# A change to a kernel

A Trainium2 kernel in raw Bass. Each change is traced through the code before it is run; then its result is given, and at the end why.

## The inputs

From the reference program:

~~~python
kernel_name = 'mk_gnn_ffn_d4_gnn_r32_7aec33'
~~~

The reference program's inputs, by name, type and shape:

~~~text
x: float32 [3125, 256]
src: int32 [53125]
dst: int32 [53125]
edge_attr_3: float32 [53125, 3]
edge_weight: float32 [53125]
L0_gnn_W_neigh: float32 [256, 256]
L0_gnn_W_self: float32 [256, 256]
L0_gnn_b_self: float32 [256]
L0_ffn_attention_mask: float32 [8, 1, 1, 128]
L0_ffn_wr: float32 [256, 1]
L0_ffn_br: float32 [1]
L0_ffn_w1: float32 [256, 1024]
L0_ffn_b1: float32 [1024]
L0_ffn_w2: float32 [1024, 256]
L0_ffn_b2: float32 [256]
L1_gnn_W: float32 [256, 256]
L1_gnn_a_src: float32 [8, 32]
L1_gnn_a_dst: float32 [8, 32]
L1_gnn_edge_W: float32 [256, 3]
L1_gnn_edge_b: float32 [256]
L1_gnn_bias: float32 [256]
L1_ffn_gate_w: float32 [256, 8]
L1_ffn_gate_b: float32 [8]
L1_ffn_w1: float32 [8, 256, 1024]
L1_ffn_b1: float32 [8, 1024]
L1_ffn_w2: float32 [8, 1024, 256]
L1_ffn_b2: float32 [8, 256]
L2_gnn_weight_l: float32 [256, 256]
L2_gnn_bias_l: float32 [256]
L2_gnn_weight_r: float32 [256, 256]
L2_gnn_bias_r: float32 [256]
L2_ffn_gamma: float32 [256]
L2_ffn_beta: float32 [256]
L2_ffn_Wr: float32 [256, 8]
L2_ffn_br: float32 [8]
L2_ffn_W1: float32 [8, 256, 512]
L2_ffn_b1: float32 [8, 512]
L2_ffn_W2: float32 [8, 512, 256]
L2_ffn_b2: float32 [8, 256]
L3_gnn_W1: float32 [256, 128]
L3_gnn_b1: float32 [128]
L3_gnn_W2: float32 [128, 256]
L3_gnn_b2: float32 [256]
L3_ffn_W1: float32 [256, 1024]
L3_ffn_b1: float32 [1024]
L3_ffn_Wg: float32 [1024, 8]
L3_ffn_bg: float32 [8]
L3_ffn_Wd: float32 [8, 1024, 256]
L3_ffn_bd: float32 [8, 256]
~~~

## The kernel

This version passes the check below. Parts that the changes do not touch are left out, as marked.

~~~python
import concourse.bass as bass
from concourse import mybir
from concourse.bass import ds
from contextlib import ExitStack
F32, I32, U32 = mybir.dt.float32, mybir.dt.int32, mybir.dt.uint32
ALU, ACT, AX = mybir.AluOpType, mybir.ActivationFunctionType, mybir.AxisListType
P = 128
NODES, D = 3125, 256
EDGES = 53125
NT = 26
ROWS = NT * P
FULL = NODES // P
REST = NODES - FULL * P
ET = 416
# ... lines 15 to 20 left out
LANES = 4
BF16 = mybir.dt.bfloat16
ST = 25
# ... lines 24 to 32 stand in the diff
    def sb(name, shape, dt=F32):
        return stack.enter_context(nc.sbuf_tensor(g.tag + name, shape, dt))
    g.x = sb("x_nodes", [P, NT, D])
    g.xn = sb("xn_nodes", [P, NT, D])
# ... lines 37 to 43 left out
    g.base = sb("pair_base", [1, ET // 2], I32)
    g.ident = sb("identity", [P, P])
    g.iota = sb("iota_row", [P, 2 * P])
    g.ones = sb("ones", [P, P])
    g.node_id = sb("node_id", [P, NT])
    g.eps = sb("eps", [P, 1])
# ... lines 50 to 61 stand in the diff
    with ExitStack() as stack:
        sem = lambda n: nc.alloc_semaphore(g.tag + n)
        x_cleared, idx_loaded = sem("x_cleared"), sem("idx_loaded")
# ... lines 65 to 67 left out
        win_sum, step = sem("win_sum"), sem("window_step")
        wi = stack.enter_context(nc.sbuf_tensor(g.tag + "window_tile", [1, ET], I32))
        df = stack.enter_context(nc.sbuf_tensor(g.tag + "dst_f", [P, ET], F32))
        first = stack.enter_context(nc.sbuf_tensor(g.tag + "pair_first", [1, ET // 2, 2], F32))
# ... lines 72 to 82 left out
        def _(pool):
            nc.gpsimd.memset(g.ident[:, :], 0.0).then_inc(ident0, 1)
            nc.gpsimd.iota(g.iota[:, :], [[1, 2 * P]], base=0, channel_multiplier=0,
                           allow_small_or_imprecise_dtypes=True).then_inc(consts, 1)
            nc.gpsimd.iota(g.node_id[:, :], [[P, NT]], base=0, channel_multiplier=1,
                           allow_small_or_imprecise_dtypes=True).then_inc(consts, 1)
            pool.wait_ge(ident0, 1)
            nc.gpsimd.affine_select(out=g.ident[:, :], in_=g.ident[:, :], compare_op=ALU.not_equal, fill=1.0,
                                    base=0, pattern=[[-1, P]], channel_multiplier=1).then_inc(consts, 1)
        @block.vector
        def _(dve):
# ... lines 94 to 101 left out
            nc.vector.tensor_scalar(g.base[:, :].unsqueeze(2), of_pair(g.dstc[0:1, :]), ROWS - 2 * P, None, ALU.min).then_inc(step, 1)
            dve.wait_ge(win, 1)
            nc.vector.tensor_scalar(first[:, :, :], of_pair(df[0:1, :]).to_broadcast([1, ET // 2, 2]), float(ROWS - 2 * P), None, ALU.min).then_inc(win, 1)
# ... lines 105 to 107 left out
            nc.vector.tensor_tensor(g.local[:, 0:ET], df[:, :], g.ps[0][:, 0:ET], ALU.subtract).then_inc(step, 1)
            dve.wait_ge(step, 4)
        @block.tensor
        def _(pe):
            pe.wait_ge(win, 2)
            pe.wait_ge(consts, 7)
            nc.tensor.matmul(g.ps[0][:, 0:ET], g.ones[0:1, :], first[0:1, :, :].rearrange("o p k -> o (p k)"), start=True, stop=True).then_inc(win_sum, 1)
def landed(eng, lanes, t):
    eng.wait_ge(lanes[t % LANES], 16 * (t // LANES + 1))
def place_counts(nc, g, pool, lo, hi):
    for t in range(lo, hi):
        if t >= LANES:
            landed(pool, g.counts_in, t - LANES)
        nc.gpsimd.indirect_dma_start(g.counts, bass.IndirectOffsetOnAxis(ap=g.cell[:, t:t + 1].bitcast(U32), axis=0),
                                     g.repeats[:, t:t + 1], None).then_inc(g.counts_in[t % LANES], 16)
def place_weights(nc, g, pool, lo, hi):
    for t in range(lo, hi):
        if t >= LANES:
            landed(pool, g.weights_in, t - LANES)
        nc.gpsimd.indirect_dma_start(g.weights, bass.IndirectOffsetOnAxis(ap=g.share_cell[:, t:t + 1].bitcast(U32), axis=0),
                                     g.shares[:, t:t + 1], None).then_inc(g.weights_in[t % LANES], 16)
def place_weights_beside(nc, g, pool, lo, hi, signal, first, steps):
    for t in range(lo, hi):
        pool.wait_ge(signal, first + (t - lo) * steps // (hi - lo))
        place_weights(nc, g, pool, t, t + 1)
def layer_norm(nc, g, table, meanwhile=None, arrived=None):
    with ExitStack() as stack:
# ... lines 135 to 239 left out
def project(nc, g, name, weights, bias, width, stage, finish, chunks=2, meanwhile=None):
# ... lines 241 to 321 left out
def load_weights(nc, g, name, pairs):
    with ExitStack() as stack:
        loaded = nc.alloc_semaphore(g.tag + name + "_loaded")
# ... lines 325 to 330 left out
def loads(nc, g, name, pairs):
    loaded = nc.alloc_semaphore(g.tag + name + "_loaded")
# ... lines 333 to 343 left out
        for lo, hi, piece in zip(g.x_cuts, g.x_cuts[1:], g.x_in):
# ... lines 345 to 349 left out
        sb = lambda n, s: stack.enter_context(nc.sbuf_tensor(g.tag + n, s, F32))
# ... lines 351 to 355 left out
G0 = 8
NG0 = ET // G0
KEYS = 1
def layer0_sums(nc, g, a, table, w_self, b_self, inv):
    key_bytes = nc.dram_tensor("key_bytes", (3, ET * P), BF16).ap()
    with ExitStack() as stack:
        sem = lambda n: nc.alloc_semaphore(g.tag + "sum_" + n)
        sb = lambda n, s, d=F32: stack.enter_context(nc.sbuf_tensor(g.tag + "sum_" + n, s, d))
        gathered = [sem(f"gathered{u}") for u in range(U)]
        key_in = [sem(f"key_in{k}") for k in range(2)]
        zeroed, weights_in, shared = sem("weights_zeroed"), sem("weights_in"), sem("shared")
        cleared, negated, far, hot, summed, added, rows_in_, row_key, stored, step, numbered, last_seen, lined, spread, ones_cast = (sem(n) for n in (
# ... lines 368 to 380 stand in the diff
        high_i = sb("high_i", [P, ET], I32)
        xnt = g.acc[:, :, :].rearrange("p t d -> p (t d)").rearrange("p (c n) -> p c n", c=2)
        block = stack.enter_context(nc.Block(g.tag + "sum_edges"))
# ... lines 384 to 386 left out
        def _(sp):
            sp.dma_start(ri[:, 0, :], a.src_row.rearrange("(k n) -> k n", n=4 * P)).then_inc(rows_in_, 16)
            sp.dma_start(edge_w[:, :], a.edge_weight_cols).then_inc(weights_in, 16)
            sp.dma_start(ri[:, 1, :], a.dst_row[1:1 + ET * P].rearrange("(k n) -> k n", n=4 * P)).then_inc(rows_in_, 16)
            sp.wait_ge(row_key, 8)
# ... lines 392 to 400 stand in the diff
                    if k >= 2:
                        sp.wait_ge(spread, 2 * KEYS * (k - 1))
                    sp.dma_start(key_line[:, k % 2, :], key_bytes[:, c * G0 * P:(c + KEYS) * G0 * P]).then_inc(key_in[k % 2], 16)
                if c >= 2:
# ... lines 405 to 417 stand in the diff
                nc.gpsimd.indirect_dma_start(rows[:, t % U, :], None, table,
                                             bass.IndirectOffsetOnAxis(ap=g.srcc[:, t:t + 1].bitcast(U32), axis=0)).then_inc(gathered[t % U], 16)
# ... lines 420 to 432 stand in the diff
                k = c // KEYS
                if c == 0 and h == 0:
                    pe.wait_ge(ones_cast, 1)
# ... lines 436 to 442 stand in the diff
                if n >= 1:
                    pe.wait_ge(used, n)
                for c in range(2):
                    last = nc.tensor.transpose(g.ps[5][:, c * P:(c + 1) * P], g.xn[:, n, c * P:(c + 1) * P], g.ident[:, :])
                last.then_inc(turned, 1)
            def own_product(n):
                pe.wait_ge(lifted, n + 1)
# ... lines 450 to 454 left out
            nc.tensor.matmul(g.ps[7][:, 0:ET], pick_last[:, :], dstf[:, :], start=True, stop=True).then_inc(last_seen, 1)
# ... lines 456 to 479 left out
        def _(act):
            def far_from(p):
                if p >= 2:
                    act.wait_ge(hot, p - 1)
                for k in range(2):
                    at = slice(k * P, P + 2 * k * P)
# ... lines 486 to 503 left out
        def _(dve):
            base = [nc.vector.alloc_register(g.tag + f"sum_base{u}") for u in range(REGS)]
            nc.vector.tensor_scalar(minus_local[:, :], g.local[:, 0:ET], -1.0, None, ALU.mult).then_inc(negated, 1)
            nc.vector.memset(addends[:, :, 0:1], 1.0).then_inc(step, 1)
            nc.vector.tensor_copy(pick_last[:, :], g.ident[:, P - 1:P].to_broadcast([P, P])).then_inc(step, 1)
            nc.vector.tensor_copy(srcf[:, :], g.srcc[:, 0:ET]).then_inc(step, 1)
            nc.vector.tensor_copy(dstf[:, :], g.dstc[:, :]).then_inc(step, 1)
            nc.vector.memset(ones3[:, :], 1.0).then_inc(ones_cast, 1)
            dve.wait_ge(rows_in_, 32)
            nc.vector.tensor_scalar(ri[:, 2, :], ri[:, 1, :], 4, None, ALU.logical_shift_right).then_inc(row_key, 1)
            nc.vector.tensor_scalar(ri[:, 3, :], ri[:, 1, :], 15, 4, ALU.bitwise_and, ALU.logical_shift_left).then_inc(row_key, 1)
            nc.vector.tensor_scalar(ri[:, 4, :], ri[:, 0, :], 8, None, ALU.logical_shift_right).then_inc(row_key, 1)
            nc.vector.tensor_scalar(ri[:, 5, :], ri[:, 0, :], 255, None, ALU.bitwise_and).then_inc(row_key, 1)
            dve.wait_ge(row_key, 4)
            nc.vector.tensor_tensor(ri[:, 3, :], ri[:, 3, :], ri[:, 4, :], ALU.add).then_inc(row_key, 1)
            nc.vector.tensor_scalar(byte[:, 0, :], ri[:, 2, :], 65536.0, None, ALU.mult).then_inc(row_key, 1)
            nc.vector.tensor_copy(byte[:, 2, :], ri[:, 5, :]).then_inc(row_key, 1)
            dve.wait_ge(row_key, 7)
            nc.vector.tensor_scalar(byte[:, 1, :], ri[:, 3, :], 256.0, None, ALU.mult).then_inc(row_key, 1)
# ... lines 523 to 534 stand in the diff
            nc.vector.tensor_tensor(own[:, :], own[:, :], low[:, :], ALU.mult).then_inc(step, 1)
            nc.vector.tensor_copy(high[:, :], high_i[:, :]).then_inc(step, 1)
            dve.wait_ge(step, 12)
            nc.vector.tensor_tensor(own[:, :], own[:, :], dstf[:, :], ALU.add).then_inc(step, 1)
            nc.vector.scalar_tensor_tensor(out=low[:, :], in0=high[:, :], scalar=-float(P), in1=dstf[:, :], op0=ALU.mult, op1=ALU.add).then_inc(step, 1)
            dve.wait_ge(step, 14)
            nc.vector.scalar_tensor_tensor(out=low_cell[:, :], in0=srcf[:, :], scalar=float(CELLS), in1=own[:, :], op0=ALU.mult, op1=ALU.add).then_inc(step, 1)
            dve.wait_ge(step, 15)
            nc.vector.scalar_tensor_tensor(out=own[:, :], in0=own[:, :], scalar=float(SRC), in1=srcf[:, :], op0=ALU.mult, op1=ALU.add).then_inc(step, 1)
            dve.wait_ge(step, 16)
            nc.vector.tensor_copy(g.cell[:, :], low_cell[:, :]).then_inc(step, 1)
            nc.vector.tensor_copy(g.share_cell[:, :], own[:, :]).then_inc(step, 1)
            dve.wait_ge(weights_in, 16)
            part = lambda k: addends[:, :, k:k + 1].rearrange("p t o -> p (t o)")
            nc.vector.tensor_copy(part(1), edge_w[:, :]).then_inc(step, 1)
            dve.wait_ge(step, 19)
            nc.vector.tensor_tensor(left[:, :], edge_w[:, :], part(1), ALU.subtract).then_inc(step, 1)
            dve.wait_ge(step, 20)
            nc.vector.tensor_copy(part(2), left[:, :]).then_inc(step, 1)
            dve.wait_ge(step, 21)
            nc.vector.tensor_tensor(part(3), left[:, :], part(2), ALU.subtract).then_inc(step, 1)
            dve.wait_ge(step, 22)
            dve.wait_ge(cleared, 2)
            def match(c, part):
                s, cols = c % 2, lambda v: v[:, c * G0:(c + 1) * G0].unsqueeze(2)
                if part in (0, 2):
                    h = part // 2
# ... lines 562 to 569 stand in the diff
                else:
                    nc.vector.tensor_tensor(high_hot[:, s, :, :], g.iota[:, 0:NT].unsqueeze(1).to_broadcast([P, G0, NT]),
                                            cols(high).to_broadcast([P, G0, NT]), ALU.is_equal).then_inc(matched, 1)
            def share(c):
                dve.wait_ge(counted, c + 1)
                at, cols = 4 * G0 * (c % 2), slice(c * G0, (c + 1) * G0)
                sums = g.ps[4][:, at:at + 4 * G0].rearrange("p (t k) -> p t k", k=4)
                nc.vector.tensor_reduce(g.shares[:, cols], sums[:, :, 1:4], AX.X, ALU.add).then_inc(shared, 1)
                nc.vector.scalar_tensor_tensor(out=g.repeats[:, cols].unsqueeze(2), in0=dstf[:, cols].unsqueeze(2), scalar=float(NODES), in1=sums[:, :, 0:1],
                                               op0=ALU.is_lt, op1=ALU.mult).then_inc(shared, 1)
            for t in range(ET):
                if t % (2 * REGS) == 0:
                    n = min(REGS, (ET - t) // 2)
                    nc.vector.reg_load(base[0:n], g.base[0:1, t // 2:t // 2 + n])
                if t % G0 in (1, 4, 5, 6):
# ... lines 585 to 607 left out
def layer0_neighbours(nc, g, w_neigh, inv):
    with ExitStack() as stack:
        product, added = nc.alloc_semaphore(g.tag + "nb_product"), nc.alloc_semaphore(g.tag + "nb_added")
# ... lines 611 to 692 left out
def layer0_ffn(nc, g, a, table):
    scratch = nc.dram_tensor("score_scratch", (ROWS,), F32).ap()
    with ExitStack() as stack:
        sb = lambda n, s: stack.enter_context(nc.sbuf_tensor(g.tag + n, s, F32))
# ... lines 697 to 699 left out
        weights = [(wr[:, :], across(a.l0f_wr)), (br[:, :], across(a.l0f_br)), (w1[:, :, :], rows_in(a.l0f_w1)),
# ... lines 701 to 703 left out
        with ExitStack() as s2:
# ... lines 705 to 707 left out
            above, ahead, same = (s2.enter_context(nc.sbuf_tensor(g.tag + n, [P, NT], F32)) for n in ("above", "ahead", "same"))
            junk = s2.enter_context(nc.sbuf_tensor(g.tag + "rank_junk", [P, 3, ROWS], F32))
            before = s2.enter_context(nc.sbuf_tensor(g.tag + "before", [P, P], F32))
# ... lines 711 to 848 left out
        sb = lambda n, s, d=F32: stack.enter_context(nc.sbuf_tensor(g.tag + n, s, d))
# ... lines 850 to 854 left out
def gat_features(nc, g, a, htable, kept, alpha, dst_chunks, bias):
    parts = nc.dram_tensor("attr_parts", (3, 3 * ET * P), BF16).ap()
    w_parts = nc.dram_tensor("edge_w_parts", (3, 4, D), BF16).ap()
    with ExitStack() as stack:
        sb = lambda n, s, d=F32: stack.enter_context(nc.sbuf_tensor(g.tag + n, s, d))
# ... lines 860 to 1037 left out
        sb = lambda n, s, d=F32: stack.enter_context(nc.sbuf_tensor(g.tag + "s_" + n, s, d))
# ... lines 1039 to 1157 left out
def edge_softmax(nc, g, alpha, dst):
    BIG = 1e30
    by_chunk = alpha[:, :, :].rearrange("p (c i) h -> p i c h", c=CH)
    with ExitStack() as stack:
        sem = lambda n: nc.alloc_semaphore(g.tag + "m_" + n)
        sb = lambda n, s, d=F32: stack.enter_context(nc.sbuf_tensor(g.tag + n, s, d))
        turned, placed, step, diff, ends, wide, expd, shared, back, home, breaks, barred, scanned, opened = (sem(n) for n in (
            "turned", "placed", "step", "diff", "ends", "wide", "exp", "shared", "back", "home", "breaks", "barred", "scanned", "opened"))
# ... lines 1166 to 1169 left out
        dist, same, before = sb("dist", [P, P], I32), sb("same_head", [P, P], I32), sb("chunk_mask", [P, 2, P])
        cand, cand2, carry, same_f, dist_f = sb("cand", [P, 2, P]), sb("cand2", [P, 2, P]), sb("carry", [P, 2]), sb("same_f", [P, P]), sb("dist_f", [P, P])
        goes_on = sb("goes_on", [P, 2, P])
        blank, zeroed = sem("blank"), [sem(f"counts_zeroed{k}") for k in range(LANES)]
# ... lines 1174 to 1238 left out
        def _(dve):
# ... lines 1240 to 1268 left out
            at = lambda r: g.ps[5][:, r * P:(r + 1) * P]
# ... lines 1270 to 1306 left out
def weighted_sum(nc, g, kept, weight, bias):
    with ExitStack() as stack:
        sem = lambda n: nc.alloc_semaphore(g.tag + "w_" + n)
        sb = lambda n, s, d=F32: stack.enter_context(nc.sbuf_tensor(g.tag + "w_" + n, s, d))
# ... lines 1311 to 1348 left out
        def _(act):
            def far_from(p):
                if p >= 2:
                    act.wait_ge(hot, p - 1)
                for k in range(2):
                    at = slice(k * P, P + 2 * k * P)
# ... lines 1355 to 1366 left out
        def _(dve):
            base = [nc.vector.alloc_register(g.tag + f"base{u}") for u in range(REGS)]
# ... lines 1369 to 1402 left out
def route(nc, g, name, logits, picks, capacity, slots, r, src, table, place=None):
    with ExitStack() as stack:
        sem = lambda n: nc.alloc_semaphore(g.tag + name + n)
        sb = lambda n, s, d=F32: stack.enter_context(nc.sbuf_tensor(g.tag + name + n, s, d))
        step, masks, counted, shifted, expd, table_stored, sorted_hot, scaled_hot, inverted, idled = (sem(n) for n in (
            "_step", "_masks", "_counted", "_shifted", "_exp", "_table_stored", "_sorted_hot", "_scaled_hot", "_inverted", "_idled"))
        T, S = r.tiles, 5 if r.weighs else 2
        room = g.acct[:, :, :].rearrange("p c n -> p (c n)").bitcast(BF16)
        piece = lambda k, lo, w: room[:, (k * (P + S * T) + lo) * NT:(k * (P + S * T) + lo + w) * NT].rearrange("p (t n) -> p t n", t=NT)
# ... lines 1412 to 1414 left out
        parts, weight_left = sb("_parts", [P, 3, NT], BF16), sb("_weight_left", [P, NT])
# ... lines 1416 to 1418 left out
        best, first = [sb(f"_best{k}", [P, NT]) for k in range(2)], sb("_first", [P, NT])
        pick = [sb(f"_pick{k}", wide) for k in range(picks)]
        tmp, rest, every, cum, totals, incl = sb("_tmp", wide), sb("_rest", wide), sb("_every", wide), sb("_cum", wide), sb("_totals", wide), sb("_incl", wide)
        zeros, ni, nf, ends = sb("_zeros", [P, NT]), sb("_ni", [P, E], I32), sb("_nf", [P, E]), sb("_ends", [P, E])
# ... lines 1423 to 1469 left out
        def _(dve):
# ... lines 1471 to 1477 left out
            left = logits
            for k in range(picks):
# ... lines 1480 to 1484 left out
                if k + 1 < picks:
                    done(nc.vector.scalar_tensor_tensor(out=rest[:, :, :], in0=pick[k][:, :, :], scalar=-1e30, in1=left[:, :, :],
                                                        op0=ALU.mult, op1=ALU.add))
                    left = rest
# ... lines 1489 to 1580 left out
    sb = lambda n, s, d=F32: stack.enter_context(nc.sbuf_tensor(g.tag + name + n, s, d))
# ... lines 1582 to 1592 left out
    return nc.gpsimd.indirect_dma_start(rows, None, table, bass.IndirectOffsetOnAxis(ap=r.take[:, t:t + 1].bitcast(U32), axis=0))
def put_rows(nc, r, y, t):
    return nc.gpsimd.indirect_dma_start(r.back, bass.IndirectOffsetOnAxis(ap=r.put[:, t:t + 1].bitcast(U32), axis=0), y, None)
# ... lines 1596 to 1633 left out
def norm_gate(nc, g, name, wg, pairs, bias, logits, out, zeros, clears, g_cols=None, b_cols=None, start=None, place=None):
# ... lines 1635 to 1637 left out
    with ExitStack() as stack:
# ... lines 1639 to 1644 left out
        sb = lambda n, sh: stack.enter_context(nc.sbuf_tensor(g.tag + name + n, sh, F32))
# ... lines 1646 to 1747 left out
        def _(dve):
# ... lines 1749 to 1776 left out
            first = 2 if twice else 1
# ... lines 1778 to 1791 left out
def layer1_ffn(nc, g, a, table):
    with ExitStack() as stack:
        sb = lambda n, s, d=F32: stack.enter_context(nc.sbuf_tensor(g.tag + n, s, d))
        wg, bg, logits = sb("gate_w", [P, 2, E]), sb("gate_b", [1, E]), sb("logits", [P, NT, E])
        r = new_route(nc, g, stack, "sw", 1, E * SLOTS, weighs=True)
        with ExitStack() as s2:
            zeros = s2.enter_context(nc.sbuf_tensor(g.tag + "zero_rows", [P, 8 * D], F32))
# ... lines 1799 to 1943 left out
def layer2_ffn(nc, g, a, table):
    with ExitStack() as stack:
        sb = lambda n, s, d=F32: stack.enter_context(nc.sbuf_tensor(g.tag + n, s, d))
# ... lines 1947 to 1953 left out
        weights = ([(w1[:, c, :].rearrange("p (e h) -> p e h", e=E), by_expert(a.l2f_w1, c)) for c in range(2)]
# ... lines 1955 to 1967 left out
        with ExitStack() as s2:
# ... lines 1969 to 1992 left out
            def _(pe):
                own = [nc.tensor.alloc_register(g.tag + f"owner{s}") for s in range(2)]
# ... lines 1995 to 2063 left out
            def _(dve):
                own = [nc.vector.alloc_register(g.tag + f"dve_owner{s}") for s in range(2)]
# ... lines 2066 to 2103 left out
def layer3_ffn(nc, g, a, table):
    NF = H3 // P
    half = H3 // 2
    hidden_rows = nc.dram_tensor("hidden_rows", (NODES, H3), F32).ap()
    with ExitStack() as stack:
        sb = lambda n, s, d=F32: stack.enter_context(nc.sbuf_tensor(g.tag + n, s, d))
        r = new_route(nc, g, stack, "top", 1, T3 * P)
        w1, b1, wd, bd = sb("w1", [P, 2, H3]), sb("b1", [P, NF]), sb("wd", [P, NF, E * D]), g.acc[:, :, :].rearrange("p t d -> p (t d)")[:, 0:E * D]
        with ExitStack() as s1:
            sb1 = lambda n, s: s1.enter_context(nc.sbuf_tensor(g.tag + n, s, F32))
            wg, bg, logits = sb1("wg", [P, NF, E]), sb1("bg", [P, E]), sb1("logits", [P, NT, E])
            weights = [(w1[:, :, :], rows_in(a.l3f_w1)), (b1[:, :], a.l3f_b1_cols), (wg[:, :, :], rows_in(a.l3f_wg)), (bg[:, :], a.l3f_bg.to_broadcast([P, E]))]
            with ExitStack() as s2:
                sem = lambda n: nc.alloc_semaphore(g.tag + "g_" + n)
                xnt = g.acct
                G, NI, COL = 2 * P, ROWS // (2 * P), 32
# ... lines 2120 to 2123 left out
                hidden, active, product, lifted, summed, used, loaded, no_nodes, blank_cols, cols_ready, fold_ready = (sem(n) for n in (
# ... lines 2125 to 2136 left out
                zeros = s2.enter_context(nc.sbuf_tensor(g.tag + "zero_row", [P, D], F32))
# ... lines 2138 to 2161 left out
                def _(pe):
# ... lines 2163 to 2171 left out
                    def router(i):
# ... lines 2173 to 2178 left out
                        for f in range(NF):
                            at = f % 4 * COL
# ... lines 2181 to 2281 left out
        with ExitStack() as s2:
# ... lines 2283 to 2286 left out
            turned, lifted, product, copied = [sem(f"turned{h}") for h in range(2)], [sem(f"lifted{h}") for h in range(2)], sem("product"), sem("copied")
# ... lines 2288 to 2294 left out
            def _(pe):
                own = [nc.tensor.alloc_register(g.tag + f"owner{s}") for s in range(2)]
# ... lines 2297 to 2326 left out
            def _(act):
                for t in range(T3):
# ... lines 2329 to 2331 left out
                    to, of = lift(t, 0)
                    nc.scalar.activation(to, of, ACT.Copy).then_inc(lifted[0], 1)
            @block.vector
            def _(dve):
                own = [nc.vector.alloc_register(g.tag + f"dve_owner{s}") for s in range(2)]
                def lift_pair(i):
                    for t in (2 * i, 2 * i + 1):
# ... lines 2339 to 2341 left out
                        to, of = lift(t, 1)
# ... lines 2343 to 2374 left out
class StepNorm:
# ... lines 2376 to 2388 left out
        for h, (lo, hi) in enumerate(zip(self.cuts, self.cuts[1:])):
# ... lines 2390 to 2394 left out
    def vector(self, dve):
        nc, g = self.nc, self.g
        for h, (lo, hi) in enumerate(zip(self.cuts, self.cuts[1:])):
# ... lines 2398 to 2407 left out
        for t in range(self.BY_ACT, NT):
            nc.vector.tensor_scalar(g.xn[:, t, :], g.x[:, t, :], g.mv[:, t, 0:1], g.rstd[:, t:t + 1],
                                    ALU.subtract, ALU.mult).then_inc(self.by_dve, 1)
def weighted_products(nc, g, a, table, bias, pairs):
    S, w = 6, -(-NODES // 8)
    half = 4 * w
    whole = NODES // P
    with ExitStack() as stack:
        sem = lambda n: nc.alloc_semaphore(g.tag + "b_" + n)
        sb = lambda n, s, d=F32: stack.enter_context(nc.sbuf_tensor(g.tag + "b_" + n, s, d))
        loaded = [sem(f"loaded{k}") for k in range(S)]
        stored, listed, fetched, used, done, lifted, numbered, biased, held = (sem(n) for n in (
            "rows_stored", "listed", "fetched", "used", "done", "lifted", "numbered", "biased", "held"))
        norm = StepNorm(nc, g, "l2_norm", stack, (0, 4, LN_FIRST, NT))
# ... lines 2422 to 2428 stand in the diff
        def _(sp):
            def load(i):
                h, s = order[i]
                sp.dma_start(weights[:, i % S, :], by_row[s * P:(s + 1) * P, h * half:(h + 1) * half]).then_inc(loaded[i % S], 16)
            for lane in g.weights_in:
                sp.wait_ge(lane, 16 * (ET // LANES))
            for i in range(S):
                load(i)
            for dst, src in pairs:
                sp.dma_start(dst, src).then_inc(held, 16)
            sp.wait_ge(numbered, 2)
# ... lines 2440 to 2446 stand in the diff
            sp.dma_start(table.rearrange("(t p) d -> p t d", p=P), g.xn[:, :, :]).then_inc(stored, 16)
            for i in range(S, len(order)):
                sp.wait_ge(used, i - S + 1)
# ... lines 2450 to 2452 left out
        def _(pool):
            nc.gpsimd.memset(idx[:, :, :], 0).then_inc(numbered, 1)
            pool.wait_ge(numbered, 1)
            nc.gpsimd.iota(idx[0:rest, 0, :], [[0, 2]], base=whole * P, channel_multiplier=1).then_inc(numbered, 1)
            pool.wait_ge(stored, 16)
            pool.wait_ge(listed, 16 * (WT - whole))
            for k in range(WT - whole):
                nc.gpsimd.indirect_dma_start(extra[:, k, :], None, table,
# ... lines 2461 to 2480 left out
        def _(act):
            norm.scalar(act)
            for h in range(2):
                for b in range(8):
# ... lines 2485 to 2488 left out
                    at = h * half + b % 4 * w
# ... lines 2490 to 2500 left out
def layer2_sums(nc, g, wl, wr):
    with ExitStack() as stack:
        turned, placed, product, added, stat, aggr = (nc.alloc_semaphore(g.tag + "o_" + n) for n in ("turned", "placed", "product", "added", "stat", "aggr"))
# ... lines 2504 to 2559 left out
        sb = lambda n, s: stack.enter_context(nc.sbuf_tensor(g.tag + n, s, F32))
# ... lines 2561 to 2565 left out
C3 = 128
# ... lines 2567 to 2570 left out
def leave_rest(nc, parts, values, rest, lo, hi):
    return nc.vector.tensor_tensor(rest, values[:, lo:hi], parts[:, 0, lo:hi], ALU.subtract)
def cut_low(nc, parts, rest, lo, hi):
    return nc.vector.tensor_tensor(parts[:, 2, lo:hi], rest, parts[:, 1, lo:hi], ALU.subtract)
class Front:
    def __init__(self, nc, g, a, stack, k):
        sem = lambda n: nc.alloc_semaphore(g.tag + "front_" + n)
        sb = lambda n, s, d=F32: stack.enter_context(nc.sbuf_tensor(g.tag + "front_" + n, s, d))
        self.nc, self.g, self.a, self.k = nc, g, a, k
        (self.loaded, self.stat, self.aggr, self.root, self.inv, self.averaged, self.centred, self.scaled, self.turned, self.lhs_ready, self.product,
         self.evicted, self.high, self.middle, self.rested, self.low, self.listed, self.rooted, self.degrees, self.own_ready, self.owned, self.offset, self.biased) = (sem(n) for n in (
            "loaded", "stat", "aggr", "root", "inv", "averaged", "centred", "scaled", "turned", "lhs_ready", "product",
            "evicted", "high", "middle", "rested", "low", "listed", "rooted", "degrees", "own_ready", "owned", "offset", "biased"))
        self.lhs, self.rest = (v.rearrange("p (s d) -> p s d", s=n) for v, n in ((k.out[:, 0:4 * D], 4), (k.out[:, 4 * D:4 * D + 10 * C3], 2)))
# ... lines 2585 to 2591 stand in the diff
            sp.dma_start(dst, src).then_inc(self.loaded, 16)
    def gpsimd(self, pool):
        nc, g, k = self.nc, self.g, self.k
        nc.gpsimd.iota(k.nodes, [[1, SRC]], base=0, channel_multiplier=0, allow_small_or_imprecise_dtypes=True).then_inc(self.listed, 1)
# ... lines 2596 to 2664 left out
    def vector(self, dve):
# ... lines 2666 to 2684 left out
        def low(c):
# ... lines 2686 to 2697 left out
        nc.vector.tensor_copy(k.own[:, :], g.ident[:, :]).then_inc(self.own_ready, 1)
        for t in range(ST):
# ... lines 2700 to 2704 left out
            nc.vector.tensor_scalar(k.hs[:, t * C3:(t + 1) * C3], g.ps[2 + t % 5][:, 0:C3], self.scale[:, t:t + 1], None, ALU.mult).then_inc(self.evicted, 1)
            if t >= 8 and t % 5 == 3:
                rest(t // 5 - 1)
            if t >= 11 and t % 5 == 1:
                low(t // 5 - 2)
        low(ST // 5 - 2)
# ... lines 2711 to 2717 stand in the diff
                                k.dinv[:, 0:ST].unsqueeze(2).to_broadcast([P, ST, C3]), ALU.mult).then_inc(self.offset, 1)
        dve.wait_ge(self.own_ready, 1)
        dve.wait_ge(self.degrees, 2)
        dve.wait_ge(self.offset, 1)
class Middle:
    def __init__(self, nc, g, stack, k):
        sem = lambda n: nc.alloc_semaphore(g.tag + "mid_" + n)
        self.nc, self.g, self.k = nc, g, k
        self.turned, self.added, self.scaled, self.shifted, self.relued, self.high, self.rested, self.middle, self.low = (sem(n) for n in (
            "turned", "added", "scaled", "shifted", "relued", "high", "rested", "middle", "low"))
        self.rest = k.out[:, 0:8 * C3].rearrange("p (s d) -> p s d", s=2)
        self.span = lambda b: (4 * b * C3, min(4 * b + 4, ST) * C3)
        self.owners_ready, self.owners_count = None, 0
# ... lines 2731 to 2744 left out
    def scalar(self, act):
        nc, hs, parts = self.nc, self.k.hs, self.k.parts
# ... lines 2747 to 2761 left out
    def vector(self, dve):
        nc, g, hs, parts = self.nc, self.g, self.k.hs, self.k.parts
# ... lines 2764 to 2775 left out
        for b in range(BANKS):
            lo, hi = self.span(b)
            r = self.rest[:, b % 2, 0:hi - lo]
            if b >= 2:
                dve.wait_ge(self.low, b - 1)
            dve.wait_ge(self.high, b + 1)
            leave_rest(nc, parts, hs, r, lo, hi).then_inc(self.rested, 1)
            if b + 1 < BANKS:
                shift(b + 1)
            dve.wait_ge(self.middle, b + 1)
            cut_low(nc, parts, r, lo, hi).then_inc(self.low, 1)
def count_products(nc, g, name, lead, parts, owners, out, own=None):
    S = 5
    with ExitStack() as stack:
        sem = lambda n: nc.alloc_semaphore(g.tag + name + n)
        sb = lambda n, s, d=F32: stack.enter_context(nc.sbuf_tensor(g.tag + name + n, s, d))
# ... lines 2792 to 2804 stand in the diff
            for lane in g.counts_in:
                sp.wait_ge(lane, 16 * (ET // LANES))
            for s in range(ST):
                if s >= S:
                    sp.wait_ge(used, s - S + 1)
                sp.dma_start(counts[:, s % S, :], g.counts[s * P * CELLS:(s + 1) * P * CELLS, :].rearrange("(p n) o -> p (n o)", p=P)).then_inc(loaded[s % S], 16)
        @block.tensor
        def _(pe):
            lead.tensor(pe)
            for s in range(ST):
                pe.wait_ge(loaded[s % S], 16 * (s // S + 1))
                lead.parts_ready(pe, s)
                if own is not None and s == ST - 1:
                    for t in range(ST):
                        w = min(P, NODES - t * P)
                        for k in range(3):
                            nc.tensor.matmul(g.ps[t // 4][:, t % 4 * P:t % 4 * P + w], parts[:, k, t * P:(t + 1) * P], own[:, 0:w], start=False, stop=False)
                for k in range(3):
                    for b in range(BANKS):
                        last = nc.tensor.matmul(g.ps[b][:, 0:cells(b)], parts[:, k, s * P:(s + 1) * P], counts[:, s % S, b * 512:b * 512 + cells(b)],
# ... lines 2825 to 2831 stand in the diff
                pe.wait_ge(lead.owners_ready, lead.owners_count)
            for k in range(3):
                if k < 2:
                    pe.wait_ge(cut, k + 1)
# ... lines 2836 to 2844 stand in the diff
        def _(act):
# ... lines 2846 to 2855 stand in the diff
                act.wait_ge(done, b + 1)
                nc.scalar.activation(out[:, b * 512:(b + 1) * 512], g.ps[b][:, :], ACT.Copy).then_inc(out_ready, 1)
        @block.gpsimd
        def _(pool):
            lead.gpsimd(pool)
        @block.vector
        def _(dve):
# ... lines 2863 to 2869 stand in the diff
                dve.wait_ge(done, b + 1)
                nc.vector.tensor_copy(out[:, b * 512:(b + 1) * 512], g.ps[b][:, :]).then_inc(out_ready, 1)
            dve.wait_ge(done, BANKS)
            nc.vector.tensor_tensor(out[:, tail:NODES], out[:, tail:NODES], g.ps[BANKS - 1][:, 0:NODES - tail], ALU.add).then_inc(out_ready, 1)
def layer3_gnn(nc, g, a, table):
    with ExitStack() as stack:
        sb = lambda n, s, d=F32: stack.enter_context(nc.sbuf_tensor(g.tag + n, s, d))
# ... lines 2877 to 2883 stand in the diff
        w2, dinv, out = k.w2, k.dinv, k.out
        count_products(nc, g, "gcn_sum1", lambda stack: Front(nc, g, a, stack, k), k.parts, k.owners, k.out)
        count_products(nc, g, "gcn_sum2", lambda stack: Middle(nc, g, stack, k), k.parts, k.owners, k.out, own=k.own)
        with ExitStack() as s2:
            product, placed = nc.alloc_semaphore(g.tag + "end_product"), nc.alloc_semaphore(g.tag + "end_placed")
# ... lines 2889 to 2926 left out
    one = lambda u: n(u.reshape(1, -1))
# ... lines 2928 to 2965 left out
~~~

## The check

Each version is built for the chip and then run in the instruction-level simulator with its race detector on. The run must end, and the outputs must be finite and agree with the reference within bounds. A version can fail by a data race, a semaphore race, a deadlock, NaN or inf, wrong values, a read of memory that it has not written, or a refusal by the build. The simulator fills memory that was never written with NaN and refuses most reads of bytes that still belong to an earlier tile. The race detector takes semaphore waits and drains, with what follows from them, as order. Queue order serves between TensorE's matmuls and transposes, except in the row-tile case below; on another engine it does not order a compute instruction's write after an earlier compute instruction's read, whatever the distance. It also counts as data races, when nothing orders them, two engines on one PSUM bank and 32-partition quadrant, reads included; two matmuls from different row tiles of one tiling mode into one bank and quadrant; and two Pool instructions in which different Q7 cores both read or both write the same 16 partitions, the cores being counted from each operand's start partition. A wait on an engine's compute instruction covers its earlier compute instructions. Most reads of SBUF or PSUM bytes last written under another tensor's name are refused, padding included.

## Change 1, to the kernel above

~~~diff
--- before.py
+++ after.py
@@ -24,9 +24,10 @@
 SRC = ST * P
 BANKS = 7
 REGS = 32
-CELLS = BANKS * 512
-TC = ET // 4
-WT = CELLS // P
+GROUPS = ET // 2
+CELLS = 3344
+TC = GROUPS // 2
+WT = -(-(NODES + GROUPS) // P)
 class Core:
     pass
 def tensors(nc, g, stack):
@@ -50,12 +51,12 @@
     g.stats = sb("ln_stats", [P, NT, 6])
     g.mv = sb("ln_mean_var", [P, NT, 2])
     g.rstd = sb("ln_rstd", [P, NT])
-    g.first_dst = sb("first_dst", [TC, 4])
+    g.first_dst = sb("first_dst", [TC, 2])
     g.cell, g.repeats = sb("count_cell", [P, ET], I32), sb("repeats", [P, ET], BF16)
     g.counts = nc.dram_tensor("edge_counts", (SRC * CELLS, 1), BF16).ap()
     g.counts_in = [nc.alloc_semaphore(f"counts_in{k}") for k in range(LANES)]
     g.share_cell, g.shares = sb("share_cell", [P, ET], I32), sb("shares", [P, ET])
-    g.weights = nc.dram_tensor("edge_weights", (CELLS * SRC, 1), F32).ap()
+    g.weights = nc.dram_tensor("edge_weights", (WT * P * SRC, 1), F32).ap()
     g.weights_in = [nc.alloc_semaphore(f"weights_in{k}") for k in range(LANES)]
     g.ps = [stack.enter_context(nc.psum_tensor(f"bank{b}", [P, 512], F32)) for b in range(8)]
 def load_graph(nc, g, a):
@@ -368,13 +369,13 @@
             "cleared", "negated", "far", "hot", "tile_summed", "tile_added", "rows_in", "row_key", "stored", "step", "numbered", "last_seen", "lined", "spread", "ones_cast"))
         matched, counted, turned, lifted, product, used, done = (sem(n) for n in (
             "matched", "counted", "turned", "lifted", "product", "used", "done"))
-        zeros = sb("zeros", [P, SRC // 2])
+        zeros = sb("zeros", [P, SRC // 4])
         edge_w, left, addends = sb("edge_w", [P, ET]), sb("edge_w_left", [P, ET]), sb("addends", [P, ET, 4], BF16)
         rows, onehot, dist = sb("rows", [P, U, D]), sb("onehot", [P, 4, 3 * P]), sb("dist", [P, 2, 3 * P])
         minus_local = sb("minus_local", [P, ET])
         ri, byte = sb("rows_i", [TC, 6, 4 * P], I32), sb("row_bytes", [TC, 3, 4 * P], BF16)
         key_line, ones3 = sb("key_line", [3, 2, KEYS * G0 * P], BF16), sb("ones3", [3, P], BF16)
-        same = sb("same", [P, 2, G0, P], BF16)
+        same = sb("same", [P, 2, 2, G0, P], BF16)
         low_hot, high_hot = sb("low_hot", [P, 2, G0, P], BF16), sb("high_hot", [P, 2, G0, NT], BF16)
         pick_last = sb("pick_last", [P, P])
         srcf, dstf, key, own, low, low_cell, high = (sb(n, [P, ET]) for n in ("srcf", "dstf", "key", "own", "low", "low_cell", "high"))
@@ -392,9 +393,9 @@
             for k in range(3):
                 sp.dma_start(key_bytes[k, :].rearrange("(k n) -> k n", n=4 * P), byte[:, k, :]).then_inc(stored, 16)
             sp.wait_ge(stored, 48)
-            half = SRC // 2
+            piece = SRC // 4
             by_row = g.weights.rearrange("(r n) o -> r (n o)", n=SRC)
-            clears = [(by_row[k * P:(k + 1) * P, h * half:(h + 1) * half], zeros[:, :]) for k in range(WT) for h in range(2)]
+            clears = [(by_row[k * P:(k + 1) * P, h * piece:(h + 1) * piece], zeros[:, :]) for k in range(WT) for h in range(4)]
             for c in range(NG0):
                 if c % KEYS == 0:
                     k = c // KEYS
@@ -405,13 +406,14 @@
                     sp.wait_ge(counted, c - 1)
                 if c == 0:
                     sp.wait_ge(cleared, 2)
-                sp.dma_start(*clears[c]).then_inc(zeroed, 16)
-            for to, of in clears[NG0:]:
+                for to, of in clears[2 * c:2 * c + 2]:
+                    sp.dma_start(to, of).then_inc(zeroed, 16)
+            for to, of in clears[2 * NG0:]:
                 sp.dma_start(to, of).then_inc(zeroed, 16)
             sp.wait_ge(zeroed, 16 * len(clears))
         @block.gpsimd
         def _(pool):
-            nc.gpsimd.iota(own[:, :], [[1, ET]], base=NODES, channel_multiplier=0, allow_small_or_imprecise_dtypes=True).then_inc(numbered, 1)
+            nc.gpsimd.iota(own[:, :], [[1, GROUPS], [0, 2]], base=NODES, channel_multiplier=0, allow_small_or_imprecise_dtypes=True).then_inc(numbered, 1)
             for t in range(ET):
                 if t >= U:
                     pool.wait_ge(summed, (t - U) // 2 + 1)
@@ -420,13 +422,14 @@
         @block.tensor
         def _(pe):
             def count(c):
-                pe.wait_ge(matched, 4 * (c + 1))
+                pe.wait_ge(matched, 6 * (c + 1))
                 if c >= 2:
                     pe.wait_ge(shared, 2 * (c - 1))
                 for k in range(G0):
                     t = c * G0 + k
                     at = 4 * (t % (2 * G0))
-                    nc.tensor.matmul(g.ps[4][:, at:at + 4], same[:, c % 2, k, :], addends[:, t, :], start=True, stop=True)
+                    for i in range(2):
+                        nc.tensor.matmul(g.ps[4][:, at:at + 4], same[:, c % 2, i, k, :], addends[:, t - t % 2 + i, :], start=(i == 0), stop=(i == 1))
                     last = nc.tensor.matmul(g.ps[6][:, 0:NT], low_hot[:, c % 2, k, :], high_hot[:, c % 2, k, :], start=(t == 0), stop=(t == ET - 1))
                 last.then_inc(counted, 1)
             def spread_keys(c, h):
@@ -436,7 +439,7 @@
                 if c % KEYS == 0 and h == 0:
                     pe.wait_ge(key_in[k % 2], 16 * (k // 2 + 1))
                 if c + h >= 1:
-                    pe.wait_ge(matched, 4 * c + 1 if h else 4 * c - 1)
+                    pe.wait_ge(matched, 6 * c + 2 if h else 6 * c - 1)
                 at = (c % KEYS * 2 + h) * 4 * P
                 nc.tensor.matmul(g.ps[7][:, :], ones3[0:3, :], key_line[0:3, k % 2, at:at + 4 * P], start=True, stop=True).then_inc(spread, 1)
             def turn(n):
@@ -523,12 +526,14 @@
             nc.vector.memset(zeros[:, :], 0.0).then_inc(cleared, 1)
             nc.vector.memset(g.acct[:, :, :], 0.0).then_inc(cleared, 1)
             nc.vector.tensor_scalar(high_i[:, :], g.dstc[:, :], 7, None, ALU.logical_shift_right).then_inc(step, 1)
-            nc.vector.tensor_copy(g.first_dst[:, :], ri[:, 1, :].rearrange("k (c n) -> k c n", c=4)[:, :, 0]).then_inc(step, 1)
-            nc.vector.memset(low[:, 0:1], 0.0).then_inc(step, 1)
+            nc.vector.tensor_copy(g.first_dst[:, :], ri[:, 1, :].rearrange("k (c n) -> k c n", c=4)[:, 0::2, 0]).then_inc(step, 1)
+            nc.vector.memset(low[:, 0:2], 0.0).then_inc(step, 1)
             dve.wait_ge(step, 7)
             nc.vector.scalar_tensor_tensor(out=key[:, :], in0=dstf[:, :], scalar=4096.0, in1=srcf[:, :], op0=ALU.mult, op1=ALU.add).then_inc(step, 1)
             dve.wait_ge(last_seen, 1)
-            nc.vector.tensor_tensor(low[:, 1:ET], dstf[:, 1:ET], g.ps[7][:, 0:ET - 1], ALU.is_equal).then_inc(step, 1)
+            in_groups = lambda v: v.rearrange("p (q k) -> p q k", k=2)
+            nc.vector.tensor_tensor(in_groups(low[:, 2:ET]), in_groups(dstf[:, 2:ET]),
+                                    in_groups(g.ps[7][:, 0:ET - 2])[:, :, 1:2].to_broadcast([P, GROUPS - 1, 2]), ALU.is_equal).then_inc(step, 1)
             dve.wait_ge(numbered, 1)
             nc.vector.tensor_tensor(own[:, :], own[:, :], dstf[:, :], ALU.subtract).then_inc(step, 1)
             dve.wait_ge(step, 10)
@@ -562,8 +567,12 @@
                     if c >= 2:
                         dve.wait_ge(counted, c - 1)
                     dve.wait_ge(spread, 2 * c + h + 1)
-                    nc.vector.tensor_tensor(same[:, s, 4 * h:4 * h + 4, :], g.ps[7][:, :].rearrange("p (t n) -> p t n", n=P),
-                                            key[:, c * G0 + 4 * h:c * G0 + 4 * h + 4].unsqueeze(2).to_broadcast([P, 4, P]), ALU.is_equal).then_inc(matched, 1)
+                    in_groups = lambda v: v.rearrange("p (q k) -> p q k", k=2)
+                    for i in range(2):
+                        nc.vector.tensor_tensor(same[:, s, i, 4 * h:4 * h + 4, :].rearrange("p (q k) n -> p q (k n)", k=2),
+                                                g.ps[7][:, :].rearrange("p (q n) -> p q n", q=2),
+                                                in_groups(key[:, c * G0 + 4 * h:c * G0 + 4 * h + 4])[:, :, i:i + 1].to_broadcast([P, 2, 2 * P]),
+                                                ALU.is_equal).then_inc(matched, 1)
                 elif part == 1:
                     nc.vector.tensor_tensor(low_hot[:, s, :, :], g.iota[:, 0:P].unsqueeze(1).to_broadcast([P, G0, P]),
                                             cols(low).to_broadcast([P, G0, P]), ALU.is_equal).then_inc(matched, 1)
@@ -2422,7 +2431,7 @@
         weights, extra, idx = sb("weights", [P, S, half]), sb("extra", [P, WT - whole, D]), sb("idx", [P, WT - whole, 2], I32)
         block = stack.enter_context(nc.Block(g.tag + "weighted_products"))
         by_row = g.weights.rearrange("(r n) o -> r (n o)", n=SRC)
-        first = a.dst_row[1:1 + ET * P].rearrange("(t n) -> t n", n=P)[:, 0:2]
+        first = a.dst_row[1:1 + ET * P].rearrange("(t n) -> t n", n=2 * P)[:, 0:2]
         rest = NODES - whole * P
         order = [(h, s) for h in range(2) for s in range(WT)]
         @block.sync
@@ -2440,7 +2449,7 @@
             sp.dma_start(idx[rest:P, 0, :], first[0:P - rest, :]).then_inc(listed, 16)
             for k in range(1, WT - whole):
                 lo = P - rest + (k - 1) * P
-                n = min(P, ET - lo)
+                n = min(P, GROUPS - lo)
                 sp.dma_start(idx[0:n, k, :], first[lo:lo + n, :]).then_inc(listed, 16)
             norm.normed(sp, norm.BY_ACT - 1)
             norm.normed(sp, NT - 1)
@@ -2585,7 +2594,7 @@
         self.scale = sb("scale", [P, NT])
         self.cuts = (0, 5, 15, ST)
         self.chunks = [(5 * c * C3, 5 * (c + 1) * C3) for c in range(ST // 5)]
-        self.owners_ready, self.owners_count = self.owned, 4
+        self.owners_ready, self.owners_count = self.owned, 2
     def sync(self, sp):
         k, a = self.k, self.a
         for dst, src in ((k.w1[:, :, :], rows_in(a.l3g_w1)), (k.w2[:, :], a.l3g_w2), (k.b1[:, :], across(a.l3g_b1)), (k.b2[:, :], a.l3g_b2.to_broadcast([P, D]))):
@@ -2711,7 +2720,7 @@
         rest(ST // 5 - 1)
         low(ST // 5 - 1)
         dve.wait_ge(self.listed, 1)
-        for c in range(4):
+        for c in range(2):
             nc.vector.tensor_scalar(k.owners[:, c, :], k.nodes[0:TC, :], g.first_dst[:, c:c + 1], None, ALU.is_equal).then_inc(self.owned, 1)
         dve.wait_ge(self.loaded, 64)
         nc.vector.tensor_tensor(k.shift.rearrange("p (t d) -> p t d", d=C3), k.b1[:, :].unsqueeze(1).to_broadcast([P, ST, C3]),
@@ -2792,13 +2801,13 @@
         loaded = [sem(f"_loaded{k}") for k in range(S)]
         used, lifted, turned, cut, left, done, out_ready = (sem(n) for n in (
             "_used", "_lifted", "_turned", "_cut", "_left", "_done", "_out_ready"))
-        counts, extra = sb("_counts", [P, S, CELLS], BF16), sb("_extra", [P, ET])
-        extra_parts, extra_rest = sb("_extra_parts", [TC, 3, 4 * C3], BF16), g.xn[0:TC, 0:2, :].rearrange("p t d -> p (t d)")
+        counts, extra = sb("_counts", [P, S, CELLS], BF16), sb("_extra", [P, GROUPS])
+        extra_parts, extra_rest = sb("_extra_parts", [TC, 3, 2 * C3], BF16), g.xn[0:TC, 0, :]
         lead = lead(stack)
         block = stack.enter_context(nc.Block(g.tag + name))
         tail = 512 * (BANKS - 1)
         width = lambda b: 512 if b < BANKS - 1 else NODES - tail
-        cells = lambda b: 512 if b < BANKS - 1 else NODES + ET - tail
+        cells = lambda b: 512 if b < BANKS - 1 else NODES + GROUPS - tail
         @block.sync
         def _(sp):
             lead.sync(sp)
@@ -2825,7 +2834,7 @@
                                                 start=(s == 0 and k == 0), stop=(s == ST - 1 and k == 2 and b == BANKS - 1))
                 last.then_inc(used, 1)
             pe.wait_ge(lifted, 2)
-            for c in range(4):
+            for c in range(2):
                 last = nc.tensor.transpose(g.ps[7][0:TC, c * P:(c + 1) * P], extra[:, c * TC:(c + 1) * TC], g.ident[:, :])
             last.then_inc(turned, 1)
             if lead.owners_ready is not None:
@@ -2836,9 +2845,9 @@
                 else:
                     pe.wait_ge(left, 2)
                 for b in range(BANKS):
-                    for c in range(4):
+                    for c in range(2):
                         last = nc.tensor.matmul(g.ps[b][:, 0:width(b)], extra_parts[:, k, c * C3:(c + 1) * C3], owners[:, c, b * 512:b * 512 + width(b)],
-                                                start=(b == BANKS - 1 and k == 0 and c == 0), stop=(k == 2 and c == 3))
+                                                start=(b == BANKS - 1 and k == 0 and c == 0), stop=(k == 2 and c == 1))
                     if k == 2:
                         last.then_inc(done, 1)
         @block.scalar
@@ -2846,10 +2855,10 @@
             first = NODES - tail
             lead.scalar(act)
             act.wait_ge(used, ST)
-            nc.scalar.activation(extra[:, :].rearrange("p (c k) -> p k c", c=4), g.ps[BANKS - 1][:, first:first + ET].rearrange("p (k c) -> p k c", c=4), ACT.Copy).then_inc(lifted, 1)
+            nc.scalar.activation(extra[:, :].rearrange("p (c k) -> p k c", c=2), g.ps[BANKS - 1][:, first:first + GROUPS].rearrange("p (k c) -> p k c", c=2), ACT.Copy).then_inc(lifted, 1)
             nc.scalar.activation(out[:, tail:SRC], g.ps[BANKS - 1][:, 0:SRC - tail], ACT.Copy).then_inc(lifted, 1)
             act.wait_ge(turned, 1)
-            nc.scalar.activation(extra_parts[:, 0, :], g.ps[7][0:TC, :], ACT.Copy).then_inc(cut, 1)
+            nc.scalar.activation(extra_parts[:, 0, :], g.ps[7][0:TC, 0:2 * C3], ACT.Copy).then_inc(cut, 1)
             act.wait_ge(left, 1)
             nc.scalar.activation(extra_parts[:, 1, :], extra_rest[:, :], ACT.Copy).then_inc(cut, 1)
             for b in range(0, BANKS - 1, 2):
@@ -2863,7 +2872,7 @@
             lead.vector(dve)
             dve.wait_ge(turned, 1)
             dve.wait_ge(cut, 1)
-            nc.vector.tensor_tensor(extra_rest[:, :], g.ps[7][0:TC, :], extra_parts[:, 0, :], ALU.subtract).then_inc(left, 1)
+            nc.vector.tensor_tensor(extra_rest[:, :], g.ps[7][0:TC, 0:2 * C3], extra_parts[:, 0, :], ALU.subtract).then_inc(left, 1)
             dve.wait_ge(cut, 2)
             nc.vector.tensor_tensor(extra_parts[:, 2, :], extra_rest[:, :], extra_parts[:, 1, :], ALU.subtract).then_inc(left, 1)
             for b in range(1, BANKS - 1, 2):
@@ -2877,7 +2886,7 @@
         k = Core()
         k.w1, k.w2, k.b1, k.b2 = sb("w1", [P, 2, C3]), sb("w2", [P, D]), sb("b1", [P, C3]), sb("b2", [P, D])
         k.dinv, k.dinv2, k.own = sb("dinv", [P, NT]), sb("dinv2", [P, NT]), sb("own", [P, P], BF16)
-        k.owners, k.parts = sb("owners", [TC, 4, SRC], BF16), sb("parts", [P, 3, ST * C3], BF16)
+        k.owners, k.parts = sb("owners", [TC, 2, SRC], BF16), sb("parts", [P, 3, ST * C3], BF16)
         k.nodes, k.hs = g.acct[:, 0, 0:SRC], g.acct[:, 1, :]
         sums = g.acc[:, :, :].rearrange("p t d -> p (t d)")
         k.out, k.shift = sums[:, 0:SRC], sums[:, ROWS:ROWS + SRC]
~~~

### Trace

1. Hunks in order.
- Constants: GROUPS=208, CELLS 3584→3344, TC stays 104, WT 28→ceil(3333/128)=27.
- `first_dst` becomes [104,2]; `g.weights` has 3456×3200 elements; `g.counts` shrinks with CELLS.
- `zeros` becomes [P,800]; `same` becomes [P,2,2,8,128] bf16.
- `clears`: four pieces per row block, two DMAs per trip, on `zeroed`.
- The iota into `own` numbers pairs.
- `count`: `matched` 6(c+1); two accumulating matmuls per slot of `g.ps[4]`.
- `spread_keys`: new `matched` values, guarding `g.ps[7]`.
- `first_dst` copy, `low` memset and compare go by pairs.
- `match`: two `is_equal` per half.
- `weighted_products`: `first` and `n` go by groups.
- `Front`: `owners` count 2.
- `count_products`: `extra`, `extra_parts`, `extra_rest`, `cells`, loops 4→2.
- `k.owners` becomes [104,2,SRC].

2. Clears. `len(clears)` is 27×4=108 and NG0=52. Trip 0 issues 0,1; trip 25 issues 50,51; trip 51 issues 102,103; `clears[104:]` issues the last four. Each piece is 128×800 fp32, the shape of `zeros`, and 4×800=3200 covers a row. Rows 0..3455 equal WT×P. The final wait is 16×108=1728, the full count, so only all increments meet it. `sp.wait_ge(cleared, 2)` at c=0 still precedes the first read of `zeros`.

3. Iota. `[[1, GROUPS], [0, 2]]` gives 416 values, `3125 + t//2`, up to 3332. Is a cell out of bounds? `low_cell` = src×3344+own with own ≤3332 <3344, and the largest value, under 3200×3344=10.7M, is exact below 2^24. `share_cell` = own×3200+src; own reaches 3332, or a padded dst whose value is set in lines left out; 3456 rows hold either if it is below ROWS. The product stays under 11.1M.

4. `matched`. Parts 0 and 2 now increment twice each, parts 1 and 3 once, six per chunk. The loop that calls `match` is left out; the old values `4*c+1` and `4*c-1` fit the order 0,1,2,3. New counts in chunk c: part 0 ends at 6c+2, part 1 at 6c+3, part 2 at 6c+5, part 3 at 6c+6. Can `spread_keys` overwrite `g.ps[7]` under a reader? For h=1 the wait is 6c+2: c=0 gives 2, c=51 gives 308, after both reads of part 0. For h=0 the wait is 6c−1 = 6(c−1)+5: c=1 gives 5, c=26 gives 155, after both reads of part 2. `count(c)` waits 6(c+1), all six writes. Only VectorE increments `matched`, so each value names one instruction.

5. Deadlock. Each new wait names the same part boundary as the old one: 4c+1→6c+2, 4c−1→6c−1, 4c+4→6c+6. The `spread`, `counted` and `shared` counts per chunk do not change. The dependency graph is the same, so no new cycle forms.

6. The compare. `g.ps[7]` holds the keys of 4 tiles × 128 edges, the same on every partition. Viewed as q=2 groups of 256, it is compared with key column 2q+i of the half, broadcast over 256. So `same[p,s,i,4h+2q+k,n]` is 1 where edge n of tile 2q+k has the key of edge p of tile 2q+i. Shapes are [P,2,256] for all three operands, and k,n are contiguous in `same`. One input is in PSUM, one in SBUF. The two instructions write different i slices and `counted ≥ c−1` guards slot s against the earlier TensorE reads.

7. The matmul. lhsT `same[:, c%2, i, k, :]` contracts over p, an edge of tile `t - t%2 + i`, which is the tile of `addends[:, t - t % 2 + i, :]`. For t=0: tiles 0,1; t=5: tiles 4,5; t=415: tiles 414,415. Groups never cross a chunk as G0=8 is even. Are two groups open in bank 4? i=0 starts and i=1 stops before the next k starts. The Trainium skill, PSUM — Partial Sum Buffer, states that a first matmul clears the bits of the bank and not the data, so finished slots keep their sums. The matmul into bank 6 comes after the pair closes. The last matmul still carries `counted`.

8. Duplicates in the scatter. Equal (src,dst) edges in the two tiles of a pair now get the same cell and the same summed value. They are written by DMAs t and t+1 in `place_counts` and `place_weights`, on different lanes; the only wait is `landed(pool, ..., t - LANES)`. Is this a new race? All 416 scatters already name the whole `g.counts`, four in flight. A collision needs a repeated edge straddling tiles 2q and 2q+1, which depends on input data not printed. Before the change such a straddling edge had `low`=1 in tile 2q+1 and went to the private cell `NODES+t`, apart from the cell used by tile 2q. After the change both edges compare against the same value, the last dst of the previous pair, so they share `own`. Two unordered DMAs then write one DRAM element. The values are identical, but no wait orders them.

9. How likely. A boundary inside a pair splits one destination's run of about 17 edges (53125/3125) into a and b, mean a×b roughly 50 to 60. Each cross pair repeats a source with chance 1/3125 if sources are uniform, about 0.018 per boundary. Over 208 boundaries that expects about 3.7 collisions. Padding edges: 53248−53125=123 lie inside tile 415 only. Whether edges are sorted by source within a destination, or drawn without repeats, is not printed; the `repeats` machinery shows that repeats are expected. Sorting by full key would lower the figure to about 208×(17/3125/2)≈0.6. The Trainium skill, DMA: Bandwidth & Descriptors, states that one queue does not order two DMAs and only the completion semaphore does.

10. `low` compare. `g.ps[7][:, 0:414]` grouped by two, element 1, is the last dst of tile 2q+1, matched against tiles 2q+2 and 2q+3. Shapes are [P,207,2]. The memset covers columns 0:2. The `step` increments keep their number.

11. `first_dst`. Row k of `ri` holds tiles 4k..4k+3; `0::2` picks the first dst of groups 2k and 2k+1. In `count_products`, `extra[p, c*104+k]` takes column 3125−3072+2k+c of bank 6, the same group. `cells(6)`=261, ending at cell 3333 ≤3344. The transposes fill `g.ps[7][0:104, 0:256]`, which is exactly what the copy and subtract read. `extra_rest` is `g.xn[0:TC,0,:]`, 256 wide. `owned` reaches 2 and the wait is 2.

12. `weighted_products`. whole=24, rest=53, WT−whole=3. k=0 takes groups 0..74, k=1 takes 75..202, k=2 takes n=min(128,208−203)=5. Three DMAs meet `listed ≥ 48`. The remaining `idx` rows were zeroed by the memset, and their weight rows are cleared.

13. Space. `same` grows by 4096 bytes per partition and `zeros` shrinks by 3200; the later buffers shrink.

14. Weighing. Counts, shapes and values close in every step but 8. The one fault is the pair of unordered scatters t and t+1 into one element of `g.counts` or `g.weights`. It depends on the drawn edges and is likely under uniform sources. The values would agree, so only the race detector would report it. The forecast is a data race, with a pass as the alternative if the inputs hold no straddling repeat.

Verdict before the run: it fails with a data race (chance of passing: 42 in 100).

### Result

The version failed with a data race.

~~~text
RaceCondition: Single-core race (core 0)
WRITE(edge_weights) without proper synchronization with prior op WRITE(edge_weights) that updates weights_in0 to 432, but this WRITE only waited on weights_in0 >= 416. Both are SDMA packets (numbered per (queue, engine) ring, over the whole run, in the order their producers registered them): prior is packet #520 on SWDGE queue 0 (qPoolDynamic) engine 14; current is packet #521 on SWDGE queue 0 (qPoolDynamic) engine 0: different SDMA engines of one queue, and nothing but a waited semaphore orders packets across engines. Remedy: wait the earlier DMA's semaphore before issuing the later one, or k [cut]
Prior Instruction I-10299 :  PL DMACopy out=[dt.float32@edge_weights_set:[[1, 11059200], [1, 1]]] in=[dt.float32@shares_set+104:[[416, 128], [1, 1]], dt.uint32@share_cell_set+104:[[416, 128], [1, 1]], R[Pool_last_index_10297]] queue=qPoolDynamic mode=Copy oob_is_err=True cce_op=AluOpType.bypass single_packet=False ant_dge_precooked=False  update:S[weights_in0]+=16
Current Instruction I-10304 :  PL DMACopy out=[dt.float32@edge_weights_set:[[1, 11059200], [1, 1]]] in=[dt.float32@shares_set+105:[[416, 128], [1, 1]], dt.uint32@share_cell_set+105:[[416, 128], [1, 1]], R[Pool_last_index_10302]] queue=qPoolDynamic mode=Copy oob_is_err=True cce_op=AluOpType.bypass single_packet=False ant_dge_precooked=False  update:S[weights_in1]+=16
~~~

## Why change 1 failed

Another version passed the same check. Against the failing version:

~~~diff
--- before.py
+++ after.py
@@ -115,18 +115,20 @@
             nc.tensor.matmul(g.ps[0][:, 0:ET], g.ones[0:1, :], first[0:1, :, :].rearrange("o p k -> o (p k)"), start=True, stop=True).then_inc(win_sum, 1)
 def landed(eng, lanes, t):
     eng.wait_ge(lanes[t % LANES], 16 * (t // LANES + 1))
+def sent(u):
+    return u % GROUPS * 2 + u // GROUPS
 def place_counts(nc, g, pool, lo, hi):
     for t in range(lo, hi):
         if t >= LANES:
             landed(pool, g.counts_in, t - LANES)
-        nc.gpsimd.indirect_dma_start(g.counts, bass.IndirectOffsetOnAxis(ap=g.cell[:, t:t + 1].bitcast(U32), axis=0),
-                                     g.repeats[:, t:t + 1], None).then_inc(g.counts_in[t % LANES], 16)
+        nc.gpsimd.indirect_dma_start(g.counts, bass.IndirectOffsetOnAxis(ap=g.cell[:, sent(t):sent(t) + 1].bitcast(U32), axis=0),
+                                     g.repeats[:, sent(t):sent(t) + 1], None).then_inc(g.counts_in[t % LANES], 16)
 def place_weights(nc, g, pool, lo, hi):
     for t in range(lo, hi):
         if t >= LANES:
             landed(pool, g.weights_in, t - LANES)
-        nc.gpsimd.indirect_dma_start(g.weights, bass.IndirectOffsetOnAxis(ap=g.share_cell[:, t:t + 1].bitcast(U32), axis=0),
-                                     g.shares[:, t:t + 1], None).then_inc(g.weights_in[t % LANES], 16)
+        nc.gpsimd.indirect_dma_start(g.weights, bass.IndirectOffsetOnAxis(ap=g.share_cell[:, sent(t):sent(t) + 1].bitcast(U32), axis=0),
+                                     g.shares[:, sent(t):sent(t) + 1], None).then_inc(g.weights_in[t % LANES], 16)
 def place_weights_beside(nc, g, pool, lo, hi, signal, first, steps):
     for t in range(lo, hi):
         pool.wait_ge(signal, first + (t - lo) * steps // (hi - lo))
~~~

The change gives both tiles of a pair one private row (`[[1, GROUPS], [0, 2]]`) and compares both against the last dst of the previous pair. A (src,dst) edge present in both tiles then gets one `share_cell`. In `place_weights`, I-10299 sends column 104 on `weights_in0`, whose 27th increment gives 16×27=432. I-10304 sends column 105 after `landed(pool, g.weights_in, t - LANES)`, that is t=101, a wait on lane 1. The newest lane-0 wait is for t=100: 16×26=416. Nothing orders the two writes. The message names no element; a repeated edge across tiles 104 and 105 is likely.

The same scatter lines stand in the passing kernel. There a destination continuing into tile t went to row `NODES`+t, so neighbouring scatters named different cells.

The rule stands in the message and in the Trainium skill, DMA: Bandwidth & Descriptors: one queue does not order the writes of two DMAs, a waited completion semaphore does.

In the passing version `sent(t)` issues columns 2q and 2q+1 at t=q and t=q+208. The `landed` wait at t=q+4 covers the first, so the order is real: a cure, in both `place_weights` and `place_counts`.

On a chip the writes would be unordered too. Both carry the pair's sum of the same `addends`, so either order likely leaves that value (not run).

The trace in hindsight. Step 8 decided it: scatters t and t+1 of a pair share a cell, with only the `t - LANES` wait on the lanes between them; columns 104 and 105 are such a pair.

These numbers of the trace hold: 16×3=48 for `listed` in step 12, 108 clears and 1728 in step 2, 155 in step 4 and 261 in step 11.

Step 4 took the order of `match` parts from the old wait values, the loop being left out; step 3 left the padded dst to left-out lines; step 9 guessed uniform sources. The result settles that these inputs hold a collision, reported in `g.weights`. The twin in `place_counts` was not reported; the passing version reorders it too. Its hunks alter only the scatter columns.

To carry over. When a change merges the key space of indirect scatters, so that two DMAs can name one destination cell, check that the later DMA waits on the earlier one's completion semaphore; a wait `LANES` back leaves the writes of neighbouring DMAs unordered.
